# A change to a kernel

A Trainium2 kernel in raw Bass. Each change is traced through the code before it is run; then its result is given, and at the end why.

## The inputs

From the reference program:

~~~python
kernel_name = 'mk_gnn_ffn_d1_gnn_r8_b8a4d5'
~~~

The reference program's inputs, by name, type and shape:

~~~text
x: float32 [1250, 768]
src: int32 [41250]
dst: int32 [41250]
L0_gnn_W1: float32 [768, 768]
L0_gnn_att_src1: float32 [768]
L0_gnn_att_dst1: float32 [768]
L0_gnn_b1: float32 [768]
L0_gnn_W2: float32 [768, 768]
L0_gnn_att_src2: float32 [768]
L0_gnn_att_dst2: float32 [768]
L0_gnn_b2: float32 [768]
L0_ffn_Wqkv: float32 [768, 2304]
L0_ffn_Wproj: float32 [768, 768]
L0_ffn_Wrouter: float32 [768, 8]
L0_ffn_W1: float32 [8, 768, 384]
L0_ffn_W2: float32 [8, 384, 768]
L0_ffn_ln1_g: float32 [768]
L0_ffn_ln1_b: float32 [768]
L0_ffn_ln2_g: float32 [768]
L0_ffn_ln2_b: float32 [768]
~~~

## The kernel

This version passes the check below. Parts that the changes do not touch are left out, as marked.

~~~python
import math
import numpy as np
import concourse.bass as bass
from concourse import mybir
from contextlib import ExitStack
N = 1250
P = 125
T = N // P
D = 768
KD = D // 128
HALF = D // 2
EDGES = 41250
H = 12
HD = D // H
NE = 8
FF = 384
# ... lines 17 to 21 left out
GQ = 250
# ... lines 23 to 26 left out
BANK = 512
S = 128
TILES = (2 * N + NE * (S - 1)) // S
ROW = D + NE
# ... lines 31 to 104 left out
        self.eng, self.sem, self.base, self.turn, self.n = eng, sem, 0, 0, 0
    def did(self, ins):
        ins.then_inc(self.sem, 1)
        self.n += 1
    def wait(self):
        self.eng.wait_ge(self.sem, self.turn + (self.base + self.n))
    def loop(self, i, per):
        self.base, self.n, self.turn, self.per = self.base + self.n, 0, i * per, per
    def end(self, turns):
        assert self.n == self.per, (self.n, self.per)
        self.base, self.n, self.turn = self.base + turns * self.per, 0, 0
def build(nc, x, src, dst, gw1, gas1, gad1, gb1, gw2, gas2, gad2, gb2,
# ... lines 117 to 130 left out
    def put(name, shape, dt, at=None):
        n = int(np.prod(shape[1:])) * size[dt]
        n = (n + 31) // 32 * 32
        if at is None:
            at = top[0]
            top[0] += n
        put.end = at + n
        assert base + put.end <= nc.sbuf_usable_end, (name, put.end)
        return nc.alloc_sbuf_tensor_at(name, shape, dt, offset=base + at)
    ident = put("ident", [128, 128], f32)
# ... lines 141 to 148 left out
    MROW = top[0]
# ... lines 150 to 152 left out
    mrow = put("mrow", [T, P], f32r, at=MROW)
    assert put.end <= top[0]
    mcol = put("mcol", [P, 2, T], f32)
# ... lines 156 to 226 left out
    digit = put("digit", [128, 3, NCOLS], f32, at=put.end)
# ... lines 228 to 237 stand in the diff
    XT = FREE
    xthi = put("xthi", [128, KD, N], f32r, at=XT)
    xtlo = put("xtlo", [128, KD, N], f32r, at=put.end)
    VAT = put.end
    val = put("val", [P, H // 2, T, 128], f32, at=VAT)
# ... lines 243 to 245 left out
    q2 = put("q2", [128, 2, N], f32r, at=put.end)
# ... lines 247 to 251 left out
    wqst = put("wqst", [128, 2, KD, 128], f32, at=put.end)
# ... lines 253 to 262 stand in the diff
    oxlo = put("oxlo", [128, 2, D - 18], f32r, at=put.end)
# ... lines 264 to 266 left out
    wrst = put("wrst", [128, KD, NE], f32, at=put.end)
    wrhl = put("wrhl", [128, KD, 2 * NE], f32r, at=put.end)
# ... lines 269 to 274 stand in the diff
    ytlo = put("ytlo", [128, KD, P], f32r, at=put.end)
    RINGS_END = put.end
    xg = put("xg", [S, 2, ROW], f32, at=RINGS)
# ... lines 278 to 292 left out
    both = put("both", [P, T, NE], f32, at=put.end)
# ... lines 294 to 310 left out
    index = put("index", [S, 2, TILES], i32, at=put.end)
    later = put("later", [S, 2, TILES], f32, at=put.end)
# ... lines 313 to 320 stand in the diff
    eslot = put("eslot", [S, TILES], i32, at=put.end)
    reach = put("reach", [S, TILES, NE + 1], f32, at=put.end)
    w1hi = put("w1hi", [128, 2, KD, FF], f32r, at=XT)
    w1lo = put("w1lo", [128, 2, KD, FF], f32r, at=put.end)
# ... lines 325 to 339 left out
    with ctx:
        ps = ctx.enter_context(nc.psum_tensor("ps", [128, 8 * BANK], f32))
        sems = {}
        def sem(name):
            if name not in sems:
                sems[name] = ctx.enter_context(nc.semaphore(name))
            return sems[name]
        def bank(b, rows=128, cols=BANK):
            return ps[0:rows, b * BANK:b * BANK + cols]
# ... lines 349 to 367 left out
        def alone(eng):
            eng.sem_inc(sem("passed"), 1)
# ... lines 370 to 379 left out
        def load_split_sp(sp, n, dram, stage, chunks):
            for k in chunks:
                if k >= 2:
                    sp.wait_ge(sem("w_lo"), KD * n + k - 1)
                sp.dma_start(stage[:, k % 2, :], dram[k * 128:(k + 1) * 128, :]).then_inc(sem(f"w_in{k % 2}"), 16)
        def split_act(act, n, stage, hi, chunks=range(KD)):
            for k in chunks:
                act.wait_ge(sem(f"w_in{k % 2}"), 16 * (KD // 2 * n + k // 2 + 1))
                act.activation(hi[:, k, :], stage[:, k % 2, :], ACT.Copy).then_inc(sem("w_hi"), 1)
        def split_pool(pool, n, stage, hi, lo, chunks=range(KD)):
            for k in chunks:
                pool.wait_ge(sem("w_hi"), KD * n + k + 1)
# ... lines 392 to 408 left out
            last.then_inc(sem("tile_raw"), 1)
# ... lines 410 to 415 left out
                pe.wait_ge(sem("tile_yfree"), T + t + 1)
# ... lines 417 to 422 left out
            last.then_inc(sem("tile_y"), 1)
# ... lines 424 to 439 left out
            act.wait_ge(sem("tile_raw"), T + t + 3)
            act.wait_ge(sem("tile_y"), T + t + 1)
            act.activation(halves(txhi2[:, t % 2, :]), two(0, 128, 3 * P), ACT.Relu).then_inc(sem("tile_hi"), 1)
        def result2(act, t):
            act.wait_ge(sem("tile_y"), T + t + 3)
# ... lines 445 to 491 left out
                .then_inc(sem("tile_yfree"), 1)
# ... lines 493 to 515 left out
        def product_score2(dve, k):
            if k == 0:
                dve.wait_ge(sem("att_in"), 64)
            dve.wait_ge(sem("w_hi"), KD + k + 1)
# ... lines 520 to 565 left out
        def v_turn(pe, t):
# ... lines 567 to 574 left out
            last.then_inc(sem("tile_raw"), 1)
        def v_half(pe, t, h):
            u = t % 2
            if t == h == 0:
                pe.wait_ge(sem("w_lo"), 3 * KD)
            if h == 0:
                pe.wait_ge(sem("tile_lo"), 2 * T + t + 3)
                if t < 2:
                    pe.wait_ge(sem("agg_read"), 2 * T + t + 1)
                else:
# ... lines 585 to 591 stand in the diff
            act.wait_ge(sem("tile_raw"), 2 * T + t + 3)
            act.activation(xthi[:, :, t * P:(t + 1) * P].rearrange("p (a k) c -> p a k c", a=2),
                           two(t % 2 * 2, 128, 3 * P).rearrange("p a (k c) -> p a k c", k=3), ACT.Copy).then_inc(sem("tile_hi"), 1)
        def v_out(act, t):
            act.wait_ge(sem("tile_y"), 2 * T + t + 3)
            act.activation(val[:, :, t, :].rearrange("p (a r) c -> p a r c", a=2),
                           two(4 + 2 * (t % 2), P, HALF).rearrange("p a (r c) -> p a r c", c=128), ACT.Copy)\
                .then_inc(sem("tile_yfree"), 1)
        def v_lower(dve, t):
            dve.wait_ge(sem("tile_hi"), 2 * T + t + 1)
            dve.tensor_tensor(xtlo[:, :, t * P:(t + 1) * P].rearrange("p (a k) c -> p a k c", a=2),
                              two(t % 2 * 2, 128, 3 * P).rearrange("p a (k c) -> p a k c", k=3),
                              xthi[:, :, t * P:(t + 1) * P].rearrange("p (a k) c -> p a k c", a=2).bitcast(f32),
                              ALU.subtract).then_inc(sem("tile_lo"), 1)
# ... lines 606 to 624 left out
        def source_row1(act, n):
# ... lines 626 to 628 left out
            act.activation(srow[0:k, 0:rows], ps[0:k, SPARE:SPARE + rows], ACT.Copy).then_inc(sem("agg_esb"), 1)
# ... lines 630 to 639 left out
        def product_score1(dve, k):
            if k == 0:
                dve.wait_ge(sem("att_in"), 32)
            dve.wait_ge(sem("w_hi"), k + 1)
# ... lines 644 to 683 left out
            pe.wait_ge(sem("tile_yfree"), T * (n + 1) + 1)
            sums(0, 0, range(T - 1))
            pe.wait_ge(sem("tile_yfree"), T * (n + 1) + 2)
# ... lines 687 to 734 left out
        def leaky(dve, n, t):
            dve.wait_ge(sem("agg_raw"), t + (T * n + 1))
            if n == 0 and t == 1:
                dve.wait_ge(sem("tile_y"), T + 2)
# ... lines 739 to 759 left out
        def agg_dve(dve, order, n, before, finish, after):
            def maximum(t):
                far_max(dve, order, n, t)
                shift_sum(dve, order, n, t)
                shift(dve, order, n, t)
            def step(k):
# ... lines 766 to 783 left out
            maximum(2)
            for k in range(T + 3):
                step(k)
            dve.wait_ge(sem("agg_w"), T * (n + 1))
# ... lines 788 to 793 stand in the diff
        NUM_AT = ((8, 13, 18, 22), (9, 13, 18, 22))
# ... lines 795 to 800 stand in the diff
        def by_pool(j):
# ... lines 802 to 808 left out
        def attention_pe(pe):
# ... lines 810 to 816 stand in the diff
                        if m:
# ... lines 818 to 826 left out
            def rough(p, e, t):
                if t == 0:
                    pe.wait_ge(sem("q_lo"), 2 * p + e + 1)
# ... lines 830 to 858 stand in the diff
                    o = ps[0:P, (3 + b) * BANK + z * GQ:(3 + b) * BANK + (z + 1) * GQ]
                    pe.matmul(o, kst[:, e, kt * P:(kt + 1) * P], qst[:, e, g * GQ:(g + 1) * GQ],
                              start=True, stop=False)
                    last = pe.matmul(o, k2[:, e, kt * P:(kt + 1) * P], q2[:, e, g * GQ:(g + 1) * GQ],
                                     start=False, stop=True)
                last.then_inc(sem("st"), 1)
            def weighted(p, e, j):
# ... lines 866 to 868 left out
                if kp == 0:
                    pe.wait_ge(sem("o_row"), 2 * NG * p + (NG * e + g + 1))
                    if not (isinstance(p, int) and p == H // 2 - 1 and NG * e + g >= NG + 2):
# ... lines 872 to 887 stand in the diff
                for j in range(LAG):
                    scores(p, e, j)
# ... lines 890 to 897 stand in the diff
                    scores(p, e, j)
                    aside(j - 0.5)
                    weighted(p, e, j - LAG)
                    aside(j)
# ... lines 902 to 904 left out
            def pair(p, last):
                head(p, 0, (p, 1))
                if not last:
                    tail(p, 0, (UNITS - 3, UNITS - 2))
                    project(p + 1, lambda: tail(p, 0, (UNITS - 1,)), lambda: start(p, 1))
                    head(p, 1, (p + 1, 0))
                    start(p + 1, 0, lambda j: weighted(p, 1, UNITS - LAG + j))
                else:
                    start(p, 1, lambda j: weighted(p, 0, UNITS - LAG + j))
                    head(p, 1, None)
                    tail(p, 1)
            for i in range(T - 2):
                v_turn(pe, i + 1)
                v_half(pe, i // 2, i % 2)
            v_turn(pe, T - 1)
            v_half(pe, T // 2 - 1, 0)
            pe.wait_ge(sem("tile_lo"), 3 * T + 2)
            project(0)
# ... lines 923 to 936 stand in the diff
                act.wait_ge(sem("wq_in"), 32 * p + 32)
                if not isinstance(p, int) or p > 0:
                    act.wait_ge(sem("qk_raw"), 6 * p)
                act.activation(wqhi[:, :, :, :].rearrange("p m k c -> p (m k c)"),
                               wqst[:, :, :, :].rearrange("p m k c -> p (m k c)"), ACT.Copy).then_inc(sem("wq_hi"), 1)
            def set_raw(p, chunks=range(6)):
                if (not isinstance(p, int) or p > 0) and chunks[0] == 0:
                    act.wait_ge(sem("qk_split"), 2 * p)
                for j in chunks:
# ... lines 946 to 948 left out
                    act.activation(raw[:, m, at:at + n], bank(c, 128, n), ACT.Copy).then_inc(sem("raw_set"), 1)
            def set_k(p, e):
                r = 64 * e
                act.wait_ge(sem("raw_set"), 6 * p + 6)
                act.wait_ge(sem("q_hi"), 2 * p + e + 1)
                act.activation(kst[64 - r:128 - r, e, :], raw[r:r + 64, 1, :], ACT.Copy).then_inc(sem("kst_set"), 1)
            def set_q(p, e):
                r = 64 * e
                act.activation(q2[r:r + 64, e, :], qst[r:r + 64, e, :].bitcast(f32), ACT.Copy).then_inc(sem("q2_set"), 1)
            def set_m(p, e, i):
                r = 64 * (1 - e)
                act.wait_ge(sem("m_raw"), 3 * p + (2 * e + i + 1))
                if i == 0:
# ... lines 962 to 971 stand in the diff
                    act.wait_ge(sem("v_set"), 2 * p + 2)
                b = (6 + (NG * e + g) % 2) * BANK
                act.activation(outt[64 * e:64 * e + HD, ds(p, 1), g * GQ:(g + 1) * GQ].rearrange("c o q -> c (o q)"),
                               ps[0:HD, b:b + GQ], ACT.Copy).then_inc(sem("o_part"), 1)
            def exps(p, e, between):
                for j in range(UNITS):
# ... lines 978 to 980 left out
                    act.activation(prhi[:, n % RING, :], bank(3 + n % 3, P, 2 * GQ), ACT.Exp, scale=float(HD) ** -0.5)
                    wait_lo(act, p, e, j - place(e, j)[1])
                    act.activation(prob[:, n % 3, :], bank(3 + n % 3, P, 2 * GQ), ACT.Exp, scale=float(HD) ** -0.5)\
                        .then_inc(sem("exp"), 1)
# ... lines 985 to 994 stand in the diff
                else:
                    for k in range(KD):
                        (steps, more)[k // 3][5 * (k % 3) + 9] = lambda k=k: split_act(act, 3, wpst, wphi, (k,))
                for g, j in enumerate(NUM_AT[0]):
                    steps[j] = lambda g=g: numerators(p, 0, g)
                if not isinstance(p, int) or p > 0:
                    steps[4] = lambda: numerators(p - 1, 1, NG - 1)
                exps(p, 0, steps)
                if not last:
                    for g, j in enumerate(NUM_AT[1]):
                        more[j] = lambda g=g: numerators(p, 1, g)
                    set_raw(p + 1, (0,))
                    numerators(p, 0, NG - 1)
                    set_raw(p + 1, range(1, 5))
                else:
                    more[4] = lambda: numerators(p, 0, NG - 1)
                    for t in range(2):
                        more[O_HI_AT[t]] = lambda t=t: o_hi(act, t)
                exps(p, 1, more)
            act.sem_inc(sem("exp"), 3)
            act.sem_inc(sem("o_part"), 2)
            for t in range(T // 2 - 1):
# ... lines 1017 to 1019 left out
                v_out(act, t)
                if t == 2:
                    split_qk(0)
            set_raw(0)
# ... lines 1024 to 1034 stand in the diff
            pair(H // 2 - 1, True)
        def lower_part(eng, p, e, j, done):
# ... lines 1037 to 1046 left out
                last.then_inc(sem("wq_lo"), 1)
        def attention_dve(dve, order):
            dve.sem_inc(sem("o_row"), 2)
            dve.sem_inc(sem("pr_lo"), 3)
            dve.wait_ge(sem("set_pool"), HEADS_CLEAR)
            def split(p, e, step):
                r = 64 * e
                if step == 0:
                    dve.wait_ge(sem("raw_set"), 6 * p + 3)
                    if not isinstance(p, int) or p > 0:
                        dve.wait_ge(sem("st"), PAIR * p + (UNITS * e - UNITS))
                    dve.tensor_copy(qst[r:r + 64, e, :], raw[r:r + 64, 0, :]).then_inc(sem("q_hi"), 1)
                elif step == 1:
                    dve.wait_ge(sem("raw_set"), 6 * p + 6)
                    dve.tensor_copy(kst[r:r + 64, e, :], raw[r:r + 64, 1, :]).then_inc(sem("k_hi"), 1)
                elif step == 2:
                    dve.wait_ge(sem("q_hi"), 2 * p + e + 1)
                    dve.tensor_tensor(qst[64 - r:128 - r, e, :], raw[r:r + 64, 0, :], qst[r:r + 64, e, :].bitcast(f32),
                                      ALU.subtract).then_inc(sem("q_lo"), 1)
                else:
                    dve.wait_ge(sem("k_hi"), 2 * p + e + 1)
                    dve.tensor_tensor(k2[r:r + 64, e, :], raw[r:r + 64, 1, :], kst[r:r + 64, e, :].bitcast(f32),
                                      ALU.subtract).then_inc(sem("qk_split"), 1)
            def maximum(p, e, t):
                dve.wait_ge(sem("rough"), 20 * p + (10 * e + t + 1))
                dve.tensor_reduce(mcol[:, e, t:t + 1], ps[0:P, 0:N], AX.X, ALU.max, negate=True).then_inc(sem("max"), 1)
            def pv_done(p, e, g):
                dve.wait_ge(sem("pv"), PAIR * p + (UNITS * e + 5 * g + 5 + PV0))
                if e == g == 0:
                    dve.wait_ge(sem("v_set"), 2 * p + 2)
# ... lines 1077 to 1079 left out
            def outputs(p, e, g):
                b = pv_done(p, e, g)
                dve.tensor_copy(zt[64 * e:64 * e + HD, g * GQ:(g + 1) * GQ], ps[HD:2 * HD, b:b + GQ]).then_inc(sem("o_row"), 1)
            def last_outputs(p, g):
# ... lines 1084 to 1088 left out
                dve.tensor_tensor(heads(p, 1, g), ps[0:HD, b:b + GQ], z, ALU.mult).then_inc(sem("o_row"), 1)
# ... lines 1090 to 1093 left out
            def quotients(p, g, both):
                order.wait()
                dve.wait_ge(sem("o_part"), 2 * NG * p + (g + 3))
                dve.tensor_tensor(heads(p, 0, g), heads(p, 0, g), zt[0:HD, g * GQ:(g + 1) * GQ], ALU.mult)
                if both:
                    last = dve.tensor_tensor(heads(p - 1, 1, g), heads(p - 1, 1, g), zt[HD:2 * HD, g * GQ:(g + 1) * GQ], ALU.mult)
                if isinstance(p, int) and p == H // 2 - 1 and g >= len(LAST_AT):
                    last.then_inc(sem("late_rows"), 1)
# ... lines 1102 to 1109 stand in the diff
                        ending(OUT_AT[e].index(j))
                    if j in steps:
                        steps[j]()
            def turn(p, both):
                steps = {LOWER_QK_AT[m]: lambda m=m: lower_qk(dve, p + 1, m) for m in range(2)}
                steps[LOWER_K2_AT] = lambda: split(p, 1, 3)
                head(p, 0, (p, 1), steps, lambda g: outputs(p, 0, g))
                for g in range(NG):
                    if g == 2:
                        outputs(p, 0, NG - 1)
                    inverse(p, g, both)
                    quotients(p, g, both)
                split(p + 1, 0, 0)
                split(p + 1, 0, 2)
                head(p, 1, (p + 1, 0), {SPLIT_AT: lambda: split(p + 1, 0, 1), SPLIT_AT + 1: lambda: split(p + 1, 0, 3)},
                     lambda g: outputs(p, 1, g))
                for step in (0, 2, 1):
                    split(p + 1, 1, step)
                outputs(p, 1, NG - 1)
            def last_turn(p):
                head(p, 0, (p, 1), {LOWER_K2_AT: lambda: split(p, 1, 3)}, lambda g: outputs(p, 0, g))
                outputs(p, 0, NG - 1)
                steps = {j: lambda g=g: inverse(p, g, True) for g, j in enumerate(LAST_AT)}
                steps.update({j + 2: lambda g=g: quotients(p, g, True) for g, j in enumerate(LAST_AT)})
                steps.update({j: lambda t=t: o_lo(dve, t) for t, j in enumerate(O_LO_AT)})
                head(p, 1, None, steps, lambda g: last_outputs(p, g))
                last_outputs(p, NG - 1)
                for g in range(len(LAST_AT), NG):
                    inverse(p, g, True)
                    quotients(p, g, True)
# ... lines 1140 to 1148 stand in the diff
                turn(i + 1, True)
            order.end(H // 2 - 2)
            last_turn(H // 2 - 1)
        def o_hi(act, t):
            if t >= 2:
                act.wait_ge(sem("o_y"), t - 1)
            act.wait_ge(sem("o_row"), NG * (H - 1) + (t // 2 + 3))
# ... lines 1156 to 1165 left out
        def o_pe(pe):
            def product(t):
                u = t % 2
                if t == 0:
                    pe.wait_ge(sem("exp"), PAIR * H // 2 + 3)
                if t == 1:
                    pe.wait_ge(sem("o_row"), NG * H + 2)
                pe.wait_ge(sem("o_lo"), t + 1)
                if t >= 2:
                    pe.wait_ge(sem("o_read"), t - 1)
# ... lines 1176 to 1183 left out
            def turn(t):
                if t == T - 1:
                    pe.wait_ge(sem("n2_row"), T)
                else:
                    pe.wait_ge(sem("n2_row"), t + 1)
                if t >= 1:
                    pe.wait_ge(sem("rows_lo"), t)
                for k in range(KD):
                    if t == T - 1 and k == KD // 2:
                        last.then_inc(sem("tile_raw"), 1)
                        pe.wait_ge(sem("n2_row"), T + 1)
                    at = k // 3 * BANK + k % 3 * P
                    last = pe.transpose(ps[:, at:at + P], xnr[:, t % 2, k * 128:(k + 1) * 128], ident[0:P, 0:P])
                last.then_inc(sem("rows_raw"), 1)
# ... lines 1198 to 1218 left out
            pe.wait_ge(sem("o_read"), T - 1)
# ... lines 1220 to 1238 left out
        def experts_pe(pe):
            def turn(j):
                pe.wait_ge(sem(f"g_in{j % 4}"), 16 * (j // 4 + 1))
                pe.wait_ge(sem("rows_lo"), T + j)
                for k in range(KD):
                    at = k // 3 * BANK + k % 3 * S
                    last = pe.transpose(ps[:, at:at + S], rows(j)[:, k * 128:(k + 1) * 128], ident[:, :])
                last.then_inc(sem("rows_raw"), 1)
# ... lines 1247 to 1293 left out
        def _(sp):
# ... lines 1295 to 1324 left out
            def weights2(k):
                if k < 2:
                    sp.wait_ge(sem("tile_y"), T + 2)
# ... lines 1328 to 1330 left out
                sp.dma_start(wst[:, k % 2, :], gw2[k * 128:(k + 1) * 128, :]).then_inc(sem(f"w_in{k % 2}"), 16)
# ... lines 1332 to 1335 left out
            def row_in(t):
# ... lines 1337 to 1341 left out
                else:
                    sp.wait_ge(sem("tile_raw"), T + t + 1)
# ... lines 1344 to 1365 left out
            sp.wait_ge(sem("tile_y"), 2 * T + 2)
# ... lines 1367 to 1377 left out
            def v_in(t):
                if t >= 3:
                    sp.wait_ge(sem("tile_raw"), 2 * T + t)
# ... lines 1381 to 1383 left out
            def load_qk(p):
                sp.wait_ge(sem("wq_lo"), p + 1)
                for m in range(2):
                    sp.dma_start(wqst[:, m, :, :], wqkv.rearrange("(k r) c -> r k c", r=128)[:, :, ds(m * D + p * 128, 128)])\
                        .then_inc(sem("wq_in"), 16)
# ... lines 1389 to 1395 stand in the diff
            for t in range(T - 2):
# ... lines 1397 to 1408 left out
            def m_row(p, e):
                r = 64 * (1 - e)
                tiles = TURNED_M[1 - e][0]
                sp.wait_ge(sem("m_set"), 3 * p + (2 * e + 1))
                sp.dma_start(q2[r:r + 1, e, 0:tiles * P].bitcast(f32).rearrange("o (t c) -> o t c", t=tiles),
                             mrow[0:tiles, :].bitcast(f32)).then_inc(sem("m_in"), 16)
# ... lines 1415 to 1425 left out
            sp.wait_ge(sem("qk_raw"), 6 * (H // 2))
# ... lines 1427 to 1433 left out
            sp.dma_start(row2[:, 0, :], bcast(ln2g)).then_inc(sem("lnrow_in"), 16)
            sp.wait_ge(sem("w_lo"), 4 * KD)
# ... lines 1436 to 1451 stand in the diff
            sp.dma_start(xg_d.rearrange("(t p) c -> p t c", p=P)[:, :, D:ROW], gate[:, :, :]).then_inc(sem("gates_out"), 16)
# ... lines 1453 to 1464 left out
        def _(pool):
# ... lines 1466 to 1470 left out
            pool.sem_inc(sem("set_pool"), 1)
# ... lines 1472 to 1477 left out
            pool.sem_inc(sem("set_pool"), 1)
            order.did(pool.iota(iota[:, :], [[1, COUNTS_IN_ROW]], base=0, channel_multiplier=0, allow_small_or_imprecise_dtypes=True))
            order.wait()
            pool.sem_inc(sem("set_pool"), 1)
# ... lines 1482 to 1490 left out
            pool.sem_inc(sem("set_pool"), 1)
# ... lines 1492 to 1500 left out
            pool.sem_inc(sem("set_pool"), 1)
            pool.sem_inc(sem("wq_lo"), 1)
            def set_v(p, e, part):
                values = val[:, ds(p, 1), :, HD * e:HD * (e + 1)].rearrange("p o t c -> p (o t) c")
# ... lines 1505 to 1515 stand in the diff
                    if by_pool(j):
                        lower_part(pool, p, e, j, "pr_lo_pool")
                    if j in steps:
                        steps[j]()
            pool.sem_inc(sem("pr_lo_pool"), 3)
# ... lines 1521 to 1525 left out
            order.did(pool.memset(k2[64:65, 0, :].bitcast(f32), 1.0))
# ... lines 1527 to 1541 stand in the diff
            head(H // 2 - 1, 0, steps)
            head(H // 2 - 1, 1, more)
# ... lines 1544 to 1563 left out
            pool.sem_inc(sem("route_consts"), 1)
            for t in range(T):
                u = t % 2
                pool.wait_ge(sem("o_read"), t + 1)
# ... lines 1568 to 1591 left out
            pool.sem_inc(sem("marked"), 1)
# ... lines 1593 to 1607 left out
        def _(pe):
            pe.sem_inc(sem("tile_raw"), 2)
            pe.sem_inc(sem("tile_y"), 2)
# ... lines 1611 to 1626 left out
                last.then_inc(sem("tile_raw"), 1)
# ... lines 1628 to 1632 left out
                            pe.wait_ge(sem("w_hi"), k + 1)
# ... lines 1634 to 1642 left out
                    last.then_inc(sem("tile_y"), 1)
# ... lines 1644 to 1647 left out
                    pe.wait_ge(sem("tile_yfree"), t + 1)
# ... lines 1649 to 1654 left out
                    last.then_inc(sem("tile_y"), 1)
# ... lines 1656 to 1672 left out
            def tile_all(j):
                pe.wait_ge(sem("cnt_read"), j + 1)
                for h in range(DIGITS):
# ... lines 1676 to 1678 left out
                    def turn(r, first, last):
                        for u in range(8):
                            pe.wait_ge(sem("ohg_ready"), r * 8 + (ALL_STEPS * c + u + 1))
                            pe.matmul(bank(3, P, PACK), ohdg[:, u % 4, :], ohsg[:, u % 4, :],
                                      start=first and u == 0, stop=last and u == 7).then_inc(sem("ohg_free"), 1)
# ... lines 1684 to 1709 left out
                                    pe.wait_ge(sem("tile_yfree"), T + 1 + (i > 0))
# ... lines 1711 to 1733 left out
        def _(act):
# ... lines 1735 to 1753 left out
                act.wait_ge(sem("tile_raw"), t + 1)
# ... lines 1755 to 1759 left out
                act.wait_ge(sem("tile_raw"), t + 3)
                if t in SOURCES_AT:
                    source_row1(act, SOURCES_AT.index(t))
                act.wait_ge(sem("tile_y"), t + 1)
                act.activation(halves(txhi[:, t % 2, :]), two(0, 128, 3 * P), ACT.Copy).then_inc(sem("tile_hi"), 1)
            def result1(t):
                act.wait_ge(sem("tile_y"), t + 3)
# ... lines 1767 to 1781 left out
                act.activation(whi2[:, k, :], wst[:, k % 2, :], ACT.Copy).then_inc(sem("w_hi"), 1)
# ... lines 1783 to 1790 left out
                act.activation(whi[:, k, :], wall[:, k, :], ACT.Copy).then_inc(sem("w_hi"), 1)
# ... lines 1792 to 1874 left out
            def ahead(k):
                if k == 2:
# ... lines 1877 to 1883 stand in the diff
                    v_higher(act, 1)
# ... lines 1885 to 1888 left out
            def last_hi():
                act.wait_ge(sem("logit_raw"), T - 1)
                act.wait_ge(sem("tile_raw"), 3 * T + 3)
# ... lines 1892 to 1906 left out
            act.activation(wrhl[:, :, 0:NE], wrst[:, :, :], ACT.Copy).then_inc(sem("route_act"), 1)
# ... lines 1908 to 1916 left out
            def split_w1(j):
# ... lines 1918 to 1920 left out
                act.activation(w1hi[:, j % 2, :, :].rearrange("p k c -> p (k c)"),
                               w1all[:, ds(e, 1), :, :].rearrange("p o k c -> p (o k c)"), ACT.Copy).then_inc(sem("w1_hi"), 1)
# ... lines 1923 to 1937 left out
            def gelu(j):
# ... lines 1939 to 1941 left out
                act.activation(gel[:, :], bank(2, S, FF), ACT.Gelu).then_inc(sem("gelu"), 1)
            def ht_hi(j):
# ... lines 1944 to 1946 left out
                act.activation(hthi[:, :, :].rearrange("p f c -> p (f c)"), bank(3, 128, KF * S), ACT.Copy).then_inc(sem("ht_hi"), 1)
# ... lines 1948 to 1955 left out
            act.wait_ge(sem("w1_in"), 16 * NE)
# ... lines 1957 to 1982 left out
        def _(dve):
            order = Order(dve, sem("dve_order"))
            dve.sem_inc(sem("tile_lo"), 2)
            dve.sem_inc(sem("tile_yfree"), 2)
# ... lines 1987 to 2018 left out
                dve.wait_ge(sem("w_hi"), k + 1)
# ... lines 2020 to 2037 left out
                    .then_inc(sem("tile_yfree"), 1)
# ... lines 2039 to 2047 left out
                dve.wait_ge(sem("w_hi"), KD + k + 1)
# ... lines 2049 to 2069 left out
            def tile_all(j):
                for h in range(DIGITS):
                    c = DIGITS * j + h
                    nodes = iota[:, :].rearrange("p (c four) -> p c four", four=DIGITS)[:, :, h]
                    def turn(r, first):
                        for u in range(8):
                            dve.wait_ge(sem("ohg_free"), r * 8 + (ALL_STEPS * c + u + 5))
                            if first and u == 0:
                                s_col = d_col = selfc[:, j:j + 1]
                            else:
                                q = r * 8 + (u - 1)
                                s_col, d_col = edge[:, 0, ds(q, 1)], edge[:, 1, ds(q, 1)]
                            dve.tensor_scalar(ohdg[:, u % 4, :], iota[:, j * P:(j + 1) * P], d_col, None, ALU.is_equal)
                            dve.tensor_scalar(ohsg[:, u % 4, :], nodes, s_col, None, ALU.is_equal).then_inc(sem("ohg_ready"), 1)
# ... lines 2084 to 2203 left out
            dve.tensor_scalar(flag[0:1, 0:1], ps[0:1, 2 * BANK:2 * BANK + 1], 0.0, None, ALU.is_gt).then_inc(sem("start_dve"), 1)
# ... lines 2205 to 2216 left out
            with dve.Else():
                order.n = at_branch
                dve.memset(ps[0:P, 2 * BANK:4 * BANK], 0.0).then_inc(sem("cleared"), 1)
# ... lines 2220 to 2244 left out
            def finish2(t, u):
# ... lines 2246 to 2248 left out
                dve.sem_inc(sem("agg_read"), 1)
                dve.sem_inc(sem("x1_row"), 1)
# ... lines 2251 to 2261 left out
                    dve.wait_ge(sem(f"xres_in{u}"), 32 * ((k - 2) // 2 + 1))
                    order.did(dve.tensor_tensor(xres[:, u, :], xres[:, u, :], brow[:, :], ALU.add))
# ... lines 2264 to 2270 stand in the diff
                if k in (T, T + 1):
# ... lines 2272 to 2283 left out
            def residual(t):
# ... lines 2285 to 2292 left out
                dve.sem_inc(sem("o_read"), 1)
                moments(row, u, 0, "c")
            def last_residual():
# ... lines 2296 to 2305 left out
                dve.sem_inc(sem("o_read"), 1)
# ... lines 2307 to 2316 left out
            def last_lo():
                dve.wait_ge(sem("tile_hi"), 3 * T + 1)
                dve.tensor_tensor(ytlo[:, 0:3, :], bank(0, 128, 3 * P).rearrange("p (k c) -> p k c", k=3),
                                  ythi[:, 0:3, :].bitcast(f32), ALU.subtract).then_inc(sem("tile_lo"), 1)
                dve.wait_ge(sem("rows_hi"), T)
                dve.tensor_tensor(ytlo[:, 3:KD, :], bank(1, 128, 3 * P).rearrange("p (k c) -> p k c", k=3),
                                  ythi[:, 3:KD, :].bitcast(f32), ALU.subtract).then_inc(sem("rows_lo"), 1)
            def top(t):
# ... lines 2325 to 2329 left out
                dve.sem_inc(sem("logit_read"), 1)
# ... lines 2331 to 2390 left out
            tiles, cum, first, limit = (ecol[:, c, :] for c in range(4))
# ... lines 2392 to 2531 left out
~~~

## The check

Each version is built for the chip and then run in the instruction-level simulator with its race detector on. The run must end, and the outputs must be finite and agree with the reference within bounds. A version can fail by a data race, a semaphore race, a deadlock, NaN or inf, wrong values, a read of memory that it has not written, or a refusal by the build. The simulator fills memory that was never written with NaN and refuses most reads of bytes that still belong to an earlier tile. The race detector takes semaphore waits and drains, with what follows from them, as order. Queue order serves between TensorE's matmuls and transposes, except in the row-tile case below; on another engine it does not order a compute instruction's write after an earlier compute instruction's read, whatever the distance. It also counts as data races, when nothing orders them, two engines on one PSUM bank and 32-partition quadrant, reads included; two matmuls from different row tiles of one tiling mode into one bank and quadrant; and two Pool instructions in which different Q7 cores both read or both write the same 16 partitions, the cores being counted from each operand's start partition. A wait on an engine's compute instruction covers its earlier compute instructions. Most reads of SBUF or PSUM bytes last written under another tensor's name are refused, padding included.

## Change 1, to the kernel above

~~~diff
--- before.py
+++ after.py
@@ -228,10 +228,10 @@
     xres = put("xres", [P, 2, D], f32, at=W2AT)
     xab = put("xab", [P, D], f32, at=put.end)
     xnb = put("xnb", [P, D], f32, at=put.end)
-    wvhi = put("wvhi", [128, KD, D], f32r, at=put.end)
     WVAT = put.end
-    wvst = put("wvst", [128, KD, D], f32, at=WVAT)
-    wvlo = put("wvlo", [128, KD, D], f32r, at=WVAT)
+    wv = put("wv", [128, 2, 2, KD, HALF], f32r, at=WVAT)
+    wvs = put("wvs", [128, 2, 2, KD, HALF], f32, at=WVAT)
+    VTIN = put.end
     vtin = put("vtin", [P, 3, D], f32, at=put.end)
     lnrow = put("lnrow", [P, 2, D], f32, at=ATT)
     GRAPH_TOP = top[0]
@@ -253,10 +253,13 @@
     prob = put("prob", [P, 3, 2 * GQ], f32, at=put.end)
     prhi = put("prhi", [P, RING, 2 * GQ], f32r, at=put.end)
     prlo = put("prlo", [P, RING, 2 * GQ], f32r, at=put.end)
-    vhi = put("vhi", [P, 2, T, 128], f32r, at=put.end)
-    vlo = put("vlo", [P, 2, T, HD], f32r, at=put.end)
+    vhi1 = put("vhi1", [P, T, 128], f32r, at=put.end)
+    vlo1 = put("vlo1", [P, T, HD], f32r, at=put.end)
     zt = put("zt", [128, N], f32, at=put.end)
-    ATT_END = put.end
+    assert put.end <= VTIN
+    vhi0 = put("vhi0", [P, T, 128], f32r, at=VTIN)
+    vlo0 = put("vlo0", [P, T, HD], f32r, at=put.end)
+    vhi, vlo = (vhi0, vhi1), (vlo0, vlo1)
     wphi = put("wphi", [128, KD, D], f32r, at=XT)
     wplo = put("wplo", [128, KD, D], f32r, at=put.end)
     oxhi = put("oxhi", [128, 2, D - 18], f32r, at=put.end)
@@ -269,6 +272,7 @@
     assert put.end <= VAT
     w1all = put("w1all", [128, NE, KD, FF], f32, at=HEADS)
     RINGS = put.end
+    xain1 = put("xain1", [P, D], f32, at=RINGS - 4 * KD * FF)
     accr = put("accr", [P, 2, D], f32, at=RINGS)
     xnr = put("xnr", [P, 2, D], f32, at=put.end)
     ythi = put("ythi", [128, KD, P], f32r, at=put.end)
@@ -313,8 +317,7 @@
     twice = put("twice", [P, T], f32, at=put.end)
     marked = put("marked", [P, 2, T], f32, at=put.end)
     mark16 = put("mark16", [P, 2 * T], f16, at=put.end)
-    xain1 = put("xain1", [P, D], f32, at=max(ATT_END, put.end))
-    xg3 = put("xg3", [S, ROW], f32, at=put.end - 4 * D)
+    xg3 = put("xg3", [S, ROW], f32, at=put.end)
     gslot = put("gslot", [S, TILES], f32, at=put.end)
     gjunk = put("gjunk", [S, 2, NE], f32, at=put.end)
     upto = put("upto", [S, NE], i32, at=put.end)
@@ -585,7 +588,7 @@
                     pe.wait_ge(sem("tile_yfree"), 2 * T + t + 1)
             for k in range(KD):
                 last = three(pe, bank(4 + 2 * u + h, P, HALF), xthi[:, k, t * P:(t + 1) * P], xtlo[:, k, t * P:(t + 1) * P],
-                             wvhi[:, k, h * HALF:(h + 1) * HALF], wvlo[:, k, h * HALF:(h + 1) * HALF], k == 0, k == KD - 1)
+                             wv[:, h, 0, k, :], wv[:, h, 1, k, :], k == 0, k == KD - 1)
             if h == 1:
                 last.then_inc(sem("tile_y"), 1)
         def v_higher(act, t):
@@ -788,6 +791,7 @@
         PV0 = UNITS + RING
         PAIR = 2 * UNITS
         ROUGH_AT = ((3, 5, 7, 9, 11, 13, 15, 17, 19, 21), (6, 8, 9.5, 11, 12.5, 14, 15.5, 17, 20, 21.5))
+        FIRST_ROUGH_AT, FIRST_MAXIMA_AT = (2.5,) + ROUGH_AT[0][1:], 4
         OUT_AT = ((9, 13, 19, 23), (8, 14, 19, 23))
         MAXIMA_AT = ((23,), (18.5, 23))
         TURNED_M = ((T,), (8, T))
@@ -795,6 +799,12 @@
         O_HI_AT, O_LO_AT = (18, 21), (20, 24)
         LAST_AT = (1, 5, 10)
         SPLIT_AT, SET_K_AT, SET_Q_AT, SPLIT_QK_AT, LOWER_QK_AT, LOWER_K2_AT = 2, (0, 3), 7, 9, (12, 14), 17
+        def first(p, e):
+            return isinstance(p, int) and p == 0 and e == 0
+        def maxima_bank(p, e, i):
+            return (3, 7)[i] if first(p, e) else 0
+        def rough_at(p, e):
+            return FIRST_ROUGH_AT if first(p, e) else ROUGH_AT[e]
         def place(e, j):
             n = UNITS * e + j
             return n % 3, 2 if n < 2 else 3
@@ -810,7 +820,7 @@
             pe.sem_inc(sem("pv"), PV0)
             def project(p, between=None, ahead=None):
                 pe.wait_ge(sem("wq_lo"), p + 2)
-                if not isinstance(p, int):
+                if not isinstance(p, int) or p > 0:
                     pe.wait_ge(sem("m_set"), 3 * p)
                 for m in range(2):
                     for c, (at, n) in enumerate(CHUNKS):
@@ -830,29 +840,33 @@
                     pe.wait_ge(sem("k_hi"), 2 * p + e + 1)
                     pe.wait_ge(sem("kst_set"), 2 * p + e + 1)
                     pe.wait_ge(sem("raw_set"), 6 * p + 6)
-                    if e == 1:
+                    if e == 1 and first(p, 0):
+                        pe.wait_ge(sem("max"), T)
+                    elif e == 1:
                         pe.wait_ge(sem("m_set"), 3 * p + 2)
                 else:
                     pe.wait_ge(sem("max"), 20 * p + 10 * e + t)
-                    if e == 0 and t == TURNED_M[1][0]:
+                    if e == 0 and t == TURNED_M[1][0] and not first(p, e):
                         pe.wait_ge(sem("m_set"), 3 * p + 1)
                 for c, (a, b) in enumerate(((0, 512), (512, 1024), (1024, N))):
                     last = pe.matmul(bank(c, P, b - a), qst[:, e, t * P:(t + 1) * P],
                                      kst[:, e, a:b], start=True, stop=True)
                 last.then_inc(sem("rough"), 1)
             def maxima(p, e, i):
-                tiles = TURNED_M[1 - e][i]
+                tiles, b = TURNED_M[1 - e][i], maxima_bank(p, e, i) * BANK
                 pe.wait_ge(sem("max"), 20 * p + 10 * e + tiles)
                 if i == 0:
-                    last = pe.transpose(ps[0:tiles, 0:P], mcol[:, e, 0:tiles], ident[0:P, 0:P])
+                    last = pe.transpose(ps[0:tiles, b:b + P], mcol[:, e, 0:tiles], ident[0:P, 0:P])
                 else:
                     for t in range(TURNED_M[1 - e][0], T):
-                        at = (t - TURNED_M[1 - e][0]) * P
+                        at = b + (t - TURNED_M[1 - e][0]) * P
                         last = pe.transpose(ps[0:1, at:at + P], mcol[:, e, t:t + 1], ident[0:P, 0:P])
                 last.then_inc(sem("m_raw"), 1)
             def scores(p, e, j):
                 g, kp = j // 5, j % 5
                 b, ago = place(e, j)
+                if first(p, e) and j * GQ == 5 * TURNED_M[1][0] * P:
+                    pe.wait_ge(sem("m_set"), 2)
                 pe.wait_ge(sem("exp"), PAIR * p + (UNITS * e + j - ago + 1 + 3))
                 for z in range(2):
                     kt = 2 * kp + z
@@ -872,16 +886,18 @@
                         pe.wait_ge(sem("o_part"), 2 * NG * p + (NG * e + g + 1))
                 if j == 0:
                     pe.wait_ge(sem("v_set"), 2 * p + e + 1)
+                if j == 5 and first(p, e):
+                    pe.wait_ge(sem("m_set"), 2)
                 b = (6 + (NG * e + g) % 2) * BANK
                 for z in range(2):
                     kt = 2 * kp + z
                     hi, lo = prhi[:, r, z * GQ:(z + 1) * GQ], prlo[:, r, z * GQ:(z + 1) * GQ]
-                    pe.matmul(ps[:, b:b + GQ], vhi[:, e, kt, :], hi, start=kt == 0, stop=False)
-                    pe.matmul(ps[0:HD, b:b + GQ], vlo[:, e, kt, :], hi, start=False, stop=False)
-                    last = pe.matmul(ps[:, b:b + GQ], vhi[:, e, kt, :], lo, start=False, stop=kt == T - 1)
+                    pe.matmul(ps[:, b:b + GQ], vhi[e][:, kt, :], hi, start=kt == 0, stop=False)
+                    pe.matmul(ps[0:HD, b:b + GQ], vlo[e][:, kt, :], hi, start=False, stop=False)
+                    last = pe.matmul(ps[:, b:b + GQ], vhi[e][:, kt, :], lo, start=False, stop=kt == T - 1)
                 last.then_inc(sem("pv"), 1)
             def start(p, e, between=lambda j: None):
-                pe.wait_ge(sem("m_set"), 3 * p + (e + 2))
+                pe.wait_ge(sem("m_set"), 1 if first(p, e) else 3 * p + (e + 2))
                 pe.wait_ge(sem("m_in"), 32 * p + (16 * e + 16))
                 pe.wait_ge(sem("qk_split"), 2 * p + (e + 1))
                 pe.wait_ge(sem("q2_set"), 2 * p + (e + 1))
@@ -890,8 +906,10 @@
                     between(j)
             def head(p, e, other):
                 def aside(at):
-                    if other is not None and at in ROUGH_AT[e]:
-                        rough(*other, ROUGH_AT[e].index(at))
+                    if other is not None and at in rough_at(p, e):
+                        rough(*other, rough_at(p, e).index(at))
+                    if first(p, e) and at == FIRST_MAXIMA_AT:
+                        maxima(0, 0, 1)
                     if other is not None and at in MAXIMA_AT[e]:
                         maxima(*other, MAXIMA_AT[e].index(at))
                 for j in range(LAG, UNITS):
@@ -923,14 +941,15 @@
             v_half(pe, T // 2 - 1, 1)
             for t in range(T):
                 rough(0, 0, t)
+                if t == T - 1:
+                    pe.wait_ge(sem("tile_yfree"), 3 * T + 1)
+                    start(0, 0)
+                v_half(pe, (T + t) // 2, t % 2)
                 if t == TURNED_M[1][0] - 1:
                     maxima(0, 0, 0)
-                v_half(pe, (T + t) // 2, t % 2)
-            maxima(0, 0, 1)
-            pe.wait_ge(sem("tile_yfree"), 3 * T + 2)
-            start(0, 0)
-            with pe.Fori(0, H // 2 - 1) as p:
-                pair(p, False)
+            pair(0, False)
+            with pe.Fori(0, H // 2 - 2) as i:
+                pair(i + 1, False)
             pair(H // 2 - 1, True)
         def attention_act(act):
             def split_qk(p):
@@ -962,10 +981,10 @@
                     if e == 1 or not isinstance(p, int) or p > 0:
                         act.wait_ge(sem("m_in"), 32 * p + 16 * e)
                     tiles = TURNED_M[1 - e][0]
-                    act.activation(mrow[0:tiles, :], bank(0, tiles, P), ACT.Copy).then_inc(sem("m_set"), 1)
+                    act.activation(mrow[0:tiles, :], bank(maxima_bank(p, e, i), tiles, P), ACT.Copy).then_inc(sem("m_set"), 1)
                 else:
                     at = P * TURNED_M[1 - e][0]
-                    act.activation(q2[r:r + 1, e, at:N], bank(0, 1, N - at), ACT.Copy).then_inc(sem("m_set"), 1)
+                    act.activation(q2[r:r + 1, e, at:N], bank(maxima_bank(p, e, i), 1, N - at), ACT.Copy).then_inc(sem("m_set"), 1)
             def numerators(p, e, g):
                 act.wait_ge(sem("pv"), PAIR * p + (UNITS * e + 5 * g + 5 + PV0))
                 if e == g == 0:
@@ -985,10 +1004,15 @@
                     if j in between:
                         between[j]()
             def pair(p, last):
-                steps = {SET_K_AT[0]: lambda: set_k(p, 1), SET_Q_AT: lambda: set_q(p, 1), MAXIMA_AT[0][0]: lambda: set_m(p, 1, 0)}
+                steps = {SET_Q_AT: lambda: set_q(p, 1), MAXIMA_AT[0][0]: lambda: set_m(p, 1, 0)}
                 more = {}
+                if first(p, 0):
+                    steps[1] = lambda: v_out(act, T - 1)
+                    steps[math.ceil(FIRST_MAXIMA_AT) + 1] = lambda: set_m(0, 0, 1)
+                else:
+                    steps[SET_K_AT[0]] = lambda: set_k(p, 1)
                 if not last:
-                    steps[SPLIT_QK_AT] = lambda: split_qk(p + 1)
+                    steps[6 if first(p, 0) else SPLIT_QK_AT] = lambda: split_qk(p + 1)
                     more = {LAG - 1: lambda: set_raw(p + 1, (5,)), SET_K_AT[1]: lambda: set_k(p + 1, 0),
                             SET_Q_AT: lambda: set_q(p + 1, 0), math.ceil(MAXIMA_AT[1][0]): lambda: set_m(p + 1, 0, 0),
                             MAXIMA_AT[1][1]: lambda: set_m(p + 1, 0, 1)}
@@ -1024,11 +1048,11 @@
             set_k(0, 0)
             v_out(act, T // 2 - 1)
             set_q(0, 0)
-            for t in range(T // 2, T):
-                if t == T - 1:
+            for t in range(T // 2, T - 1):
+                if t == T - 2:
                     set_m(0, 0, 0)
                 v_out(act, t)
-            set_m(0, 0, 1)
+            set_k(0, 1)
             pair(0, False)
             with act.Fori(0, H // 2 - 2) as i:
                 pair(i + 1, False)
@@ -1102,8 +1126,8 @@
             def head(p, e, other, steps, ending):
                 for j in range(UNITS):
                     for at in (j - 0.5, j):
-                        if other is not None and at in ROUGH_AT[e]:
-                            maximum(*other, ROUGH_AT[e].index(at))
+                        if other is not None and at in rough_at(p, e):
+                            maximum(*other, rough_at(p, e).index(at))
                     if not by_pool(j):
                         lower_part(dve, p, e, j, "pr_lo")
                     if j in OUT_AT[e]:
@@ -1140,9 +1164,10 @@
             for step in range(4):
                 split(0, 0, step)
             for t in range(T):
+                if t == T - 1:
+                    for step in (0, 2, 1):
+                        split(0, 1, step)
                 maximum(0, 0, t)
-            for step in (0, 2, 1):
-                split(0, 1, step)
             turn(0, False)
             with dve.Fori(0, H // 2 - 2) as i:
                 order.loop(i, NG)
@@ -1389,7 +1414,7 @@
             x_in(0)
             x_in(1)
             for k in range(KD):
-                sp.dma_start(wvst[:, k, :], wqkv[k * 128:(k + 1) * 128, 2 * D:3 * D]).then_inc(sem(f"w_in{k % 2}"), 16)
+                sp.dma_start(wvs[:, :, 1, k, :], wqkv[k * 128:(k + 1) * 128, 2 * D:3 * D].rearrange("r (h c) -> r h c", h=2)).then_inc(sem(f"w_in{k % 2}"), 16)
             sp.wait_ge(sem("scored"), scores2(T, 0))
             sp.dma_start(lnrow[:, 0, :], bcast(ln1g)).then_inc(sem("lnrow_in"), 16)
             sp.dma_start(lnrow[:, 1, :], bcast(ln1b)).then_inc(sem("lnrow_in"), 16)
@@ -1436,16 +1461,20 @@
             sp.dma_start(row2[:, 1, :], bcast(ln2b)).then_inc(sem("lnrow_in"), 16)
             leave(sp, "sync")
             enter(sp, "sync", PH_ATT)
+            def w1_in(e):
+                sp.dma_start(w1all[:, e, :, :], w1.rearrange("e (k r) f -> e r k f", r=128)[e, :, :, :]).then_inc(sem("w1_in"), 16)
             for t in range(T):
                 u = t % 2
-                if t < NE:
-                    sp.dma_start(w1all[:, t, :, :], w1.rearrange("e (k r) f -> e r k f", r=128)[t, :, :, :]).then_inc(sem("w1_in"), 16)
+                if t < NE - 1:
+                    w1_in(t)
                 if t + 2 < T:
                     sp.wait_ge(sem("o_read"), t + 1)
                     residual_in(t + 2)
                 sp.wait_ge(sem("n2_row"), t + 1 if t < T - 1 else T + 1)
                 for a, b in CUTS:
                     sp.dma_start(xg_d[t * P + a:t * P + b, 0:D], xnr[a:b, u, :]).then_inc(sem(f"xg_out{u}"), 16)
+            sp.wait_ge(sem("o_read"), T)
+            w1_in(NE - 1)
             for u in range(2):
                 sp.wait_ge(sem(f"xg_out{u}"), 16 * T)
             sp.wait_ge(sem("route_dve"), GATES)
@@ -1505,11 +1534,11 @@
                 if part == 0:
                     pool.wait_ge(sem("pv"), PAIR * p + (UNITS * e - UNITS + PV0))
                     alone(pool)
-                    pool.tensor_copy(vhi[:, e, :, 0:HD], values).then_inc(sem("v_hi"), 1)
+                    pool.tensor_copy(vhi[e][:, :, 0:HD], values).then_inc(sem("v_hi"), 1)
                 else:
                     pool.wait_ge(sem("v_hi"), 2 * p + (e + 1))
                     alone(pool)
-                    pool.tensor_tensor(vlo[:, e, :, :], values, vhi[:, e, :, 0:HD].bitcast(f32), ALU.subtract)\
+                    pool.tensor_tensor(vlo[e][:, :, :], values, vhi[e][:, :, 0:HD].bitcast(f32), ALU.subtract)\
                         .then_inc(sem("v_set"), 1)
             def head(p, e, steps):
                 for j in range(UNITS):
@@ -1527,15 +1556,32 @@
             order.did(pool.memset(k2[0:1, 1, :].bitcast(f32), 1.0))
             order.wait()
             pool.sem_inc(sem("set_pool"), 1)
-            pool.wait_ge(sem("tile_y"), 3 * T + 2)
-            order.did(pool.memset(vhi[:, :, :, HD:].bitcast(f32), 1.0))
-            order.wait()
-            pool.wait_ge(sem("tile_yfree"), 3 * T + 2)
-            set_v(0, 0, 0)
-            set_v(0, 0, 1)
-            with pool.Fori(0, H // 2 - 1) as p:
-                head(p, 0, {0: lambda: set_v(p, 1, 0), 5: lambda: set_v(p, 1, 1)})
+            def first_values(a, b):
+                order.wait()
+                order.did(pool.tensor_copy(vhi0[:, a:b, 0:HD], val[:, 0, a:b, 0:HD]))
+                order.wait()
+                alone(pool)
+                order.did(pool.tensor_tensor(vlo0[:, a:b, :], val[:, 0, a:b, 0:HD], vhi0[:, a:b, 0:HD].bitcast(f32), ALU.subtract))
+                order.wait()
+            def last_values():
+                pool.wait_ge(sem("tile_yfree"), 3 * T + 2)
+                first_values(T - 1, T)
+                pool.sem_inc(sem("v_hi"), 1)
+                pool.sem_inc(sem("v_set"), 1)
+            def ones_set():
+                order.did(pool.memset(vhi1[:, :, HD:].bitcast(f32), 1.0))
+                order.wait()
+                set_v(0, 1, 0)
+            pool.wait_ge(sem("tile_raw"), 3 * T + 2)
+            order.did(pool.memset(vhi0[:, :, HD:].bitcast(f32), 1.0))
+            pool.wait_ge(sem("tile_yfree"), 3 * T + 1)
+            first_values(0, T - 1)
+            def turn(p, steps):
+                head(p, 0, steps)
                 head(p, 1, {0: lambda: set_v(p + 1, 0, 0), 5: lambda: set_v(p + 1, 0, 1)})
+            turn(0, {0: last_values, 2: ones_set, 5: lambda: set_v(0, 1, 1)})
+            with pool.Fori(0, H // 2 - 2) as i:
+                turn(i + 1, {0: lambda: set_v(i + 1, 1, 0), 5: lambda: set_v(i + 1, 1, 1)})
             steps, more = {0: lambda: set_v(H // 2 - 1, 1, 0), 5: lambda: set_v(H // 2 - 1, 1, 1)}, {}
             for k in range(KD):
                 (steps, more)[k // 3][5 * (k % 3) + 10] = lambda k=k: split_pool(pool, 3, wpst, wphi, wplo, (k,))
@@ -1877,7 +1923,7 @@
                     for m in range(2):
                         act.wait_ge(sem(f"w_in{m}"), 16 * (KD // 2 * 3))
                 if 0 <= k - 2 < KD:
-                    act.activation(wvhi[:, k - 2, :], wvst[:, k - 2, :], ACT.Copy).then_inc(sem("w_hi"), 1)
+                    act.activation(wv[:, :, 0, k - 2, :], wvs[:, :, 1, k - 2, :], ACT.Copy).then_inc(sem("w_hi"), 1)
                 if k == T:
                     v_higher(act, 0)
                 if k == T + 1:
@@ -2264,7 +2310,7 @@
             def after2(k):
                 if 0 <= k - 3 < KD:
                     dve.wait_ge(sem("w_hi"), KD * 2 + k - 2)
-                    dve.tensor_tensor(wvlo[:, k - 3, :], wvst[:, k - 3, :], wvhi[:, k - 3, :].bitcast(f32),
+                    dve.tensor_tensor(wv[:, :, 1, k - 3, :], wvs[:, :, 1, k - 3, :], wv[:, :, 0, k - 3, :].bitcast(f32),
                                       ALU.subtract).then_inc(sem("w_lo"), 1)
                 if T - 3 <= k < T:
                     v_affine(dve, k - (T - 3))
~~~

### Trace

1. Hunks in order.
- `wvhi/wvst/wvlo` become `wv`/`wvs` `[128,2,2,KD,HALF]`, with `VTIN` named.
- `vhi`/`vlo` split into `vhi0/vlo0` (at `VTIN`) and `vhi1/vlo1`.
- `xain1` moves to `RINGS - 4*KD*FF`; `xg3` is placed at `put.end`.
- `v_half` operands change.
- New helpers `first`, `maxima_bank` (banks 3, 7) and `rough_at`.
- PE: `project`, `rough`, `maxima`, `scores`, `weighted`, `start` and `head` change; `start(0,0)` moves before the last `v_half`; pair 0 is peeled.
- ACT: `set_m` bank, `pair` steps, `v_out(T-1)` moved into the exps, `set_k(0,1)` earlier.
- DVE: maxima positions and `split(0,1,*)` move.
- SP: load of `wvs`; `w1_in(NE-1)` delayed.
- Pool: `first_values`, `last_values`, `ones_set`, peeled turn.
- ACT/DVE: slices of `wv`.

2. Weights layout. Old: 18432 + 18432 bytes. New: 2·2·6·384·4 = 36864, the same end, so `vtin` does not move. Per half the order is hi 9216, lo 9216. The DMA fills `wvs[:, :, 1, k, :]`, ACT writes `wv[:, :, 0, ...]` from it, and DVE overwrites `wv[:, :, 1, ...]` in place at identical addresses. PE reads only `wv`, whose bytes are all last written under `wv`. The DMA now lands in part of the old hi area, but `sp.wait_ge(sem("tile_y"), 2 * T + 2)` stands ahead of it in the SP text. Every destination keeps partitions in dim 0, as the Trainium skill's SBUF page requires.

3. `vhi0` over `vtin`: 10·128·4 + 10·64·4 = 7680 bytes, within 9216. Who still reads `vtin`? The `v_turn` transposes do. `tile_raw` starts at 2 and gains T per pass, so `pool.wait_ge(sem("tile_raw"), 3 * T + 2)` is the last `v_turn`. The ones go to columns 64 up and the copies fill 0:64 of tiles 0..8, then 9; `vlo0` is filled likewise. No byte that PE reads keeps the `vtin` name.

4. Values. `v_out(t)` brings `tile_yfree` to 2T+3+t. 3T+1 is `v_out(8)`, so `first_values(0, 9)` reads tiles 0..8 only; 3T+2 is `v_out(9)`, matching `first_values(T-1, T)`. `last_values` then gives `v_hi`=1 and `v_set`=1 after `order.wait()`. `set_v(0,1,0)` makes `v_hi` 2, and part 1 waits for 2 and makes `v_set` 2. The later turns use 2p+e+1 unchanged. All Pool accesses start at partition 0, so each core keeps its own partitions.

5. PE start by hand. t=7: `rough(0,0,7)`, `v_half(8,1)`, `maxima(0,0,0)` into bank 3 after `max`≥8. Bank 3 last held `v_turn(9)`; `pe.wait_ge(sem("tile_lo"), 3 * T + 2)` comes before `project(0)`, so ACT and DVE have read it. t=8: `rough(8)`, then `v_half(9,0)` needing `tile_yfree` 3T, which is `v_out(7)`. t=9: `rough(9)` needs `max`≥9, then 3T+1, then `start`.

ACT at t=8 runs `set_m(0,0,0)` (m_raw 1, present) and then `v_out(8)`, whose `tile_y` came from `v_half(8,1)`. No cycle.

6. Does `start` wait on something behind it? LAG is 3, from `tail` handling UNITS-3..UNITS-1. `scores` j=0,1,2 need `exp` 2, 3, 3, and the initial value is 3. They write banks 3, 4, 5. `m_set`≥1 frees bank 3 and `v_out(8)` frees 4 and 5. `v_half(9,1)` follows, so ACT's `v_out(9)` after exp 1 gets `tile_y` 3T+2.

7. Is `set_k(0,1)` before ACT's pair reachable? It needs `q_hi` 2, from DVE `split(0,1,0)` at t=9. That precedes `maximum(0,0,9)` and needs only `raw_set` and the earlier maximum 8, hence `rough` 9. PE supplies that without ACT's pair. Closed.

8. Head 0, j=3. `aside(2.5)` issues `rough(0,1,0)`, which waits for `max`≥10, so DVE's reads of banks 0..2 are done; bank 0 no longer holds maxima. DVE meets 2.5 at its own j=3. `scores` 3 needs exp 4. `weighted(0,0,0)` waits `v_set`≥1, which implies `v_out(9)` finished reading banks 6 and 7.

At j=4 `maxima(0,0,1)` writes bank 7, after that wait. ACT's step 5 reads it once `m_raw` is 2 and makes `m_set` 2. The next bank 7 write is `weighted` j=5, guarded by `if j == 5 and first(p, e)`. Bank 6 is independent.

9. q2 columns. `m_row` covers 0:1000 and `set_m(...,1)` covers 1000:1250. Scores reach column 1000 at g=4, j=20; 20·250 = 5000 = 5·8·125, so the guard fires on that unit. `project(1)` now has int p, and `or p > 0` keeps `m_set`≥3, produced at step 23. The ACT step keys 1, 5, 6, 7, 8, 13, 18, 22, 23 are distinct.

10. Does an exp overwrite `wv` still read by `v_half(9,1)`? Before `v_out(9)` ACT writes only slots 0 and 1 of `prob`/`prhi`, and the lowering writes slots 0 and 1 of `prlo`. The half still read is `VTIN`-18432 up to `VTIN`; h=0 is finished before `start`, and the `st` wait covers it. After `prlo` come `vhi1` 5120, `vlo1` 2560 and `zt` about 5000, some 12.7 KB, and the assertion bounds `zt` by `VTIN`. At most 5.7 KB of `prlo`'s tail can lie in the live half: its last three slots. Slots 0 and 1 stay clear if RING is 5 or more, or with slack; RING and the offset are left out. `vhi1` ones follow `last_values`, hence `v_out(9)`.

11. `xain1` lies in the last expert's 9216-byte slot of `w1all`. `sp.wait_ge(sem("o_read"), T)` precedes `w1_in(NE - 1)`, so the last residual has been counted. What attention buffer is at that address depends on HEADS and lines 247 to 251. The sizes suggest `wqst`, dead after `qk_raw` reaches 6·(H//2), the SP wait visible before the later loads. The first load into `xain1` and the place of `wpst` are left out. The `w1_in` count still totals 16·NE, in the same order.

12. Whether `xg3`, `gslot`, `upto` and the rest move rests on sizes in omitted lines; the waits before their writers are in omitted lines too. A shift, if there is one, is not shown to meet a live buffer.

13. Weighing. Bank 3 and bank 7 reuse, semaphore counts and the new queue orders all close on printed lines. The riskiest new access is the bank 7 transpose beside `v_out(9)`, closed by `pe.wait_ge(sem("v_set"), 2 * p + e + 1)`. What remains possible is a race from layout in omitted lines: `prlo` slot 1 against `wv`, or `xain1` and the routing buffers. None is established, so a pass is the forecast.

Verdict before the run: it passes the check (chance of passing: 71 in 100).

### Result

The version passed the check. It also gave the right result on a Trainium2 chip.

## Why change 1 passed

A near version failed with a data race:

~~~text
PsumBankConflict: PSUM bank conflict (core 0): PE WRITE(ps) and the earlier Activation READ(ps) both use PSUM bank 0, partitions 0-31, and nothing orders them: the earlier instruction is Activation instruction #717 and engine PE is only synchronized with Activation instructions through #716.
Prior Instruction I-15323 : ACT Activation wait:S[m_in]>=16 out=[dt.float32r@mrow_61_set:[[125, 10], [1, 125]]] in=[dt.float32@ps_set:[[4096, 10], [1, 125]], 0, 1, 0] func=ActivationFunctionType.Copy  update:S[m_set]++1
[cut]
~~~

From that version to this one:

~~~diff
--- before.py
+++ after.py
@@ -272,6 +272,6 @@
     assert put.end <= VAT
     w1all = put("w1all", [128, NE, KD, FF], f32, at=HEADS)
-    xain1 = put("xain1", [P, D], f32, at=put.end - 4 * KD * FF)
     RINGS = put.end
+    xain1 = put("xain1", [P, D], f32, at=RINGS - 4 * KD * FF)
     accr = put("accr", [P, 2, D], f32, at=RINGS)
     xnr = put("xnr", [P, 2, D], f32, at=put.end)
@@ -821,5 +821,5 @@
             def project(p, between=None, ahead=None):
                 pe.wait_ge(sem("wq_lo"), p + 2)
-                if not isinstance(p, int):
+                if not isinstance(p, int) or p > 0:
                     pe.wait_ge(sem("m_set"), 3 * p)
                 for m in range(2):
~~~

The easiest place to break was bank 0 between the two heads of the peeled first pair. `set_m(0, 1, 0)` copies `bank(maxima_bank(p, e, i), tiles, P)` into `mrow`; `maxima_bank` gives 0 there and `tiles` is 10. It waits `m_in` >= 16 and makes `m_set` 3. `pair(0, False)` then issues `project(1)`. Before the change the first trip ran inside `Fori`, where p was not an int, so `if not isinstance(p, int):` waited for 3·p. Peeling makes the argument the int 1, and only `or p > 0` keeps the wait, now `m_set` >= 3.

The near version lacks that term. Its message fits the read exactly: Activation #717 waits `m_in`>=16, reads 10 partitions of `ps` bank 0 into `mrow` and increments `m_set`, with PE synchronized only through #716. The PE write is not named; it is likely the first matmul of `project(1)`, whose bank line is left out. The `xain1` hunk only keeps `RINGS` at the end of `w1all`; in the near version it fell 6144 bytes lower, which moves no PSUM access.

The rule is that two engines on one PSUM bank and 32-partition quadrant need an order. The check states it, and the Trainium skill's PSUM page calls such a collision a hardware error. The near version on a chip: not run.

The trace in hindsight. The forecast was right. Step 9 decided it: it saw that `project(1)` gets an int and that `or p > 0` keeps `m_set` at 3, produced at step 23, though it did not name the bank 0 read being protected. Step 13 ranked bank 7 as riskiest; that place closes too, through steps 4 and 8.

One statement in step 4 is false. Step 4, "All Pool accesses start at partition 0": the printed Pool code has `k2[64:65, 0, :]`, which starts at 64. The value copies it discusses do start at 0.

Step 10 rested on the unprinted RING, step 11 on a guess about `wqst`, step 12 on omitted waits. The pass settles these doubts for the race detector: no race over `prlo`, `xain1` or the routing buffers.

To carry over. When a loop's first trip is peeled and guards test `isinstance(p, int)`, re-evaluate each guard with the new integer argument, including p + 1, and check that a wait protecting a PSUM bank's last reader still fires.
